# A change to a kernel

A Trainium2 kernel in raw Bass. Each change is traced through the code before it is run; then its result is given, and at the end why.

## The inputs

From the reference program:

~~~python
kernel_name = 'mk_recurrent_d1_jaxref_r2_8f5a67'
_drawn_inputs = setup_inputs
def setup_inputs(seed: int=0):
    np.random.seed(seed)
    _w = jnp.asarray
    def _L0_attn_setup():
        import jax, jax.numpy as jnp
        import numpy as np
        from jax import lax
        B, S, H = (8, 2048, 512)
        key = jax.random.key(seed)
        ks = jax.random.split(key, 9)
        x = jax.random.normal(ks[0], (B, S, H), dtype=jnp.float32)
        time_decay = jax.random.normal(ks[1], (H,), dtype=jnp.float32) * 0.01
        time_mix_k = jnp.ones((H,), dtype=jnp.float32) * 0.5
        time_mix_v = jnp.ones((H,), dtype=jnp.float32) * 0.5
        time_mix_r = jnp.ones((H,), dtype=jnp.float32) * 0.5
        sc = 1.0 / np.sqrt(H)
        Wk = jax.random.uniform(ks[2], (H, H), jnp.float32, -sc, sc)
        Wv = jax.random.uniform(ks[3], (H, H), jnp.float32, -sc, sc)
        Wr = jax.random.uniform(ks[4], (H, H), jnp.float32, -sc, sc)
        Wo = jax.random.uniform(ks[5], (H, H), jnp.float32, -sc, sc)
        return {'x': x, 'time_decay': time_decay, 'time_mix_k': time_mix_k, 'time_mix_v': time_mix_v, 'time_mix_r': time_mix_r, 'Wk': Wk, 'Wv': Wv, 'Wr': Wr, 'Wo': Wo}
    _L0_attn_in = _L0_attn_setup()
    def _L0_ffn_setup():
        import jax, jax.numpy as jnp
        import numpy as np
        INT8_MAX = 127.0
        def _absmax_scale(x, axes):
            amax = jnp.max(jnp.abs(x), axis=axes, keepdims=True)
            return jnp.maximum(amax, 1e-12) / INT8_MAX
        key = jax.random.key(seed)
        k1, k2 = jax.random.split(key)
        lhs = jax.random.normal(k1, (4, 4096, 512), dtype=jnp.float32)
        rhs = jax.random.normal(k2, (512, 512), dtype=jnp.float32)
        return {'lhs': lhs, 'rhs': rhs}
    _L0_ffn_in = _L0_ffn_setup()
    _d = {'L0_attn_x': _L0_attn_in['x'], 'L0_attn_time_decay': _L0_attn_in['time_decay'], 'L0_attn_time_mix_k': _L0_attn_in['time_mix_k'], 'L0_attn_time_mix_v': _L0_attn_in['time_mix_v'], 'L0_attn_time_mix_r': _L0_attn_in['time_mix_r'], 'L0_attn_Wk': _L0_attn_in['Wk'], 'L0_attn_Wv': _L0_attn_in['Wv'], 'L0_attn_Wr': _L0_attn_in['Wr'], 'L0_attn_Wo': _L0_attn_in['Wo'], 'L0_ffn_rhs': _L0_ffn_in['rhs']}
    _x0 = _d['L0_attn_x']
    _d['L0_attn_x'] = jax.random.normal(jax.random.fold_in(jax.random.key(seed), 1), (8, 2048, 512), dtype=_x0.dtype)
    del _x0
    return _d
def setup_inputs(seed=0):
    import zlib
    import numpy as np
    out = dict(_drawn_inputs(seed))
    spreads = {'L0_attn_time_mix_k': (0.5, 0.2),
     'L0_attn_time_mix_v': (0.5, 0.2),
     'L0_attn_time_mix_r': (0.5, 0.2)}
    factors = {'L0_attn_time_decay': 8.0}
    for name, (base, spread) in spreads.items():
        noise = np.random.default_rng([zlib.crc32(name.encode()), seed]).standard_normal(out[name].shape)
        drawn = base * np.exp(spread * noise) if base else spread * noise
        out[name] = jnp.asarray(drawn.astype(out[name].dtype))
    for name, factor in factors.items():
        out[name] = (out[name] * factor).astype(out[name].dtype)
    return out
~~~

## The kernel

This version passes the check below.

~~~python
from contextlib import ExitStack
import concourse.bass as bass
from concourse import mybir
F32 = mybir.dt.float32
I32 = mybir.dt.int32
I16 = mybir.dt.int16
F16 = mybir.dt.float16
BF16 = mybir.dt.bfloat16
ALU = mybir.AluOpType
ACT = mybir.ActivationFunctionType
AX_X = mybir.AxisListType.X
P = 128
GT = 4
RING = 16
MAGIC = 12582912.0
LOW_BASE = 16384.0
INT8_MAX = 127.0
EXPONENT = 0x7F800000
EPS = 1e-5
def mixer_kernel(nc, x, time_decay, mix_k, mix_v, mix_r, Wk, Wv, Wr, Wo, rhs, out):
    B, S, H = x.shape
    HC = H // P
    TB = S // P
    NT = B * TB
    SEQ = TB
    GTOK = GT * P
    assert HC == GT and TB == RING and H == 512 and GTOK == 512
    GS = TB // GT
    x_rows = x.rearrange("b s h -> (b s) h")
    out_rows = out.rearrange("b s h -> (b s) h")
    with ExitStack() as ctx:
        def sb(name, shape, dt=F32):
            return ctx.enter_context(nc.sbuf_tensor(name, shape, dt))
        def psum(name):
            return ctx.enter_context(nc.psum_tensor(name, [P, 512], F32))
        def sem(name):
            return ctx.enter_context(nc.semaphore(name))
        x_sb = sb("x_sb", [P, RING, H])
        xn = sb("xn", [P, 2 * GT, H])
        y = sb("y", [P, 2, H])
        bn = sb("bn", [P, 2, 6])
        mv = sb("mv", [P, 2, GT, 2])
        vpe = sb("vpe", [P, 2, GT])
        rstd = sb("rstd", [P, 2, GT])
        mrs = sb("mrs", [P, 2, GT])
        nmr = sb("nmr", [P, 2, GT])
        amax = sb("amax", [P, 2, GT])
        lscale = sb("lscale", [P, GS, GT])
        linv = sb("linv", [P, GS, GT])
        tv = sb("tv", [P, 2, GTOK])
        tr = sb("tr", [P, 2, GTOK])
        state = sb("state", [P, 2 * HC, GTOK + 1])
        v32 = sb("v32", [P, 2, GTOK])
        r32 = sb("r32", [P, 2, GTOK])
        v_hi = sb("v_hi", [P, 2, HC, GTOK], F16)
        v_lo = sb("v_lo", [P, 2, HC, GTOK], F16)
        r_hi = sb("r_hi", [P, 2, HC, GTOK], F16)
        r_lo = sb("r_lo", [P, 2, HC, GTOK], F16)
        qT = sb("qT", [P, 2 * GT, HC * P], BF16)
        gate = sb("gate", [P, 8, H])
        f1 = gate[:, 0:2, :]
        sf = gate[:, 2:4, :]
        sr = gate[:, 4:6, :]
        p2 = gate[:, 6:8, :]
        wvo_hi = sb("wvo_hi", [P, HC, H], F16)
        wvo_lo = sb("wvo_lo", [P, HC, H], F16)
        wr_hi = sb("wr_hi", [P, HC, H], F16)
        wr_lo = sb("wr_lo", [P, HC, H], F16)
        wq = sb("wq", [P, HC, H], BF16)
        rscale = sb("rscale", [P, H])
        ident = sb("ident", [P, P])
        neg_base = sb("neg_base", [P, 1])
        ident16 = sb("ident16", [P, P], BF16)
        magic = sb("magic", [P, 1])
        neg_half = sb("neg_half", [P, GT])
        minus_one = sb("minus_one", [P, GT])
        eps = sb("eps", [P, GT])
        zero = sb("zero", [P, 1])
        td = sb("td", [P, HC])
        decay = sb("decay", [P, HC])
        mix = sb("mix", [P, 2, HC])
        omix = sb("omix", [P, 2, HC])
        mabs = sb("mabs", [P, 2, HC])
        oabs = sb("oabs", [P, 2, HC])
        csum = sb("csum", [P, 2, HC])
        cinv = sb("cinv", [P, 2, HC])
        cpow = sb("cpow", [P, 2, HC])
        amix = sb("amix", [P, 2, HC])
        bmix = sb("bmix", [P, 2, HC])
        wmax = sb("wmax", [P, 5])
        wall = sb("wall", [P, 5])
        wbound = sb("wbound", [P, 2])
        wpow = sb("wpow", [P, 2])
        wrec = sb("wrec", [P, 2])
        wscale = sb("wscale", [P, 2])
        wback = sb("wback", [P, 2])
        wrow = sb("wrow", [P, 2, HC])
        wo_in, wr_in = gate[:, 0:HC, :], gate[:, HC:2 * HC, :]
        wv_in = sb("wv_in", [P, HC, H])
        rhs_in = sb("rhs_in", [P, HC, H])
        woT = sb("woT", [P, HC, H])
        colmax = sb("colmax", [P, H])
        colscale = sb("colscale", [P, HC])
        colinv = sb("colinv", [P, HC])
        R_ps, VO_ps, F_ps, Y_ps = psum("R_ps"), psum("VO_ps"), psum("F_ps"), psum("Y_ps")
        YT_ps = Y_ps[:, :].bitcast(BF16)[:, 0:H]
        XT_ps = [psum("XT0"), psum("XT1")]
        W_ps = [psum("W0"), psum("W1")]
        wr_banks = [Y_ps, W_ps[1], R_ps, VO_ps]
        wo_banks = [F_ps, W_ps[0], Y_ps, W_ps[1]]
        wvo_banks = [W_ps[0], W_ps[1], VO_ps, F_ps]
        x_loaded = [sem(f"x_loaded{r}") for r in range(RING)]
        out_stored = [sem(f"out_stored{r}") for r in range(RING)]
        wo_loaded, wv_loaded, wr_loaded, rhs_loaded = (sem(n) for n in ("wo_loaded", "wv_loaded", "wr_loaded", "rhs_loaded"))
        mix_loaded, td_loaded = sem("mix_loaded"), sem("td_loaded")
        ident_zero, ident_ready = sem("ident_zero"), sem("ident_ready")
        wo_turned, wr_turned, wvo_done = sem("wo_turned"), sem("wr_turned"), sem("wvo_done")
        woT_ready, prep_step = sem("woT_ready"), sem("prep_step")
        decay_half, decay_ready = sem("decay_half"), sem("decay_ready")
        consts_ready, mix_ready = sem("consts_ready"), sem("mix_ready")
        colmax_ready, colmax_turned, colscale_ready = sem("colmax_ready"), sem("colmax_turned"), sem("colscale_ready")
        scales_spread, rscale_ready, rhs_scaled = sem("scales_spread"), sem("rscale_ready"), sem("rhs_scaled")
        wr_max, wvo_max, wr_max_all, wvo_max_all = (sem(n) for n in ("wr_max", "wvo_max", "wr_max_all", "wvo_max_all"))
        wr_scale_ready, wvo_scale_ready, wr_hi_ready, wvo_hi_ready = (
            sem(n) for n in ("wr_scale_ready", "wvo_scale_ready", "wr_hi_ready", "wvo_hi_ready"))
        wr_ready, wvo_ready, wq_ready = sem("wr_ready"), sem("wvo_ready"), sem("wq_ready")
        bn_part, stats_done = sem("bn_part"), sem("stats_done")
        rstd_step, rstd_done = sem("rstd_step"), sem("rstd_done")
        xn_done, amax_done, lscale_done, linv_done = sem("xn_done"), sem("amax_done"), sem("lscale_done"), sem("linv_done")
        y_done, yT_done, q_done = sem("y_done"), sem("yT_done"), sem("q_done")
        xT_done, tmix_done, carry_done, scan_done = sem("xT_done"), sem("tmix_done"), sem("carry_done"), sem("scan_done")
        v32_done, r32_done = sem("v32_done"), sem("r32_done")
        v_hi_done, r_hi_done, v_lo_done, r_lo_done = sem("v_hi_done"), sem("r_hi_done"), sem("v_lo_done"), sem("r_lo_done")
        R_done, VO_done, F_done = sem("R_done"), sem("VO_done"), sem("F_done")
        sr_done, f1_done, sf_done, p2_done = sem("sr_done"), sem("f1_done"), sem("sf_done"), sem("p2_done")
        silu_done, prod_done, out_done = sem("silu_done"), sem("prod_done"), sem("out_done")
        block = ctx.enter_context(nc.Block())
        LEAD = 13
        WVO_HALVES = ((-3, 0), (-2, 1), (-1, 2), (-1, 3))
        def each_slot(eng, slot, prepare=lambda u: None):
            for u in range(-LEAD, 1):
                prepare(u)
                slot(u, u)
            with eng.Fori(0, B - 1) as b:
                for r in range(1, SEQ + 1):
                    slot(b * SEQ + r, r)
            for u in range((B - 1) * SEQ + 1, NT):
                slot(u, u)
        def live(u, ahead):
            return not isinstance(u, int) or 0 <= u + ahead < NT
        def filling(u):
            return isinstance(u, int) and u < -1
        def groups(u, r, ahead):
            return (u + ahead) // GT if isinstance(u, int) else (u - r) // GT + (r + ahead) // GT
        def wait(eng, semaphore, value):
            if not isinstance(value, int) or value > 0:
                eng.wait_ge(semaphore, value)
        @block.sync
        def _(sp):
            def prepare(u):
                if u == -11:
                    with nc.allow_non_contiguous_dma(reason="512 values, once"):
                        sp.dma_start(mix[:, 0, :], mix_v.rearrange("(c p) -> p c", p=P)).then_inc(mix_loaded, 16)
                        sp.dma_start(mix[:, 1, :], mix_r.rearrange("(c p) -> p c", p=P)).then_inc(mix_loaded, 16)
                        sp.dma_start(td[:, :], time_decay.rearrange("(c p) -> p c", p=P)).then_inc(td_loaded, 16)
                for at, tile, weight, loaded in ((-11, wr_in, Wr, wr_loaded), (-9, wo_in, Wo, wo_loaded),
                                                 (-7, wv_in, Wv, wv_loaded), (-6, rhs_in, rhs, rhs_loaded)):
                    if u == at:
                        sp.dma_start(tile[:, :, :], weight.rearrange("(c p) n -> p c n", p=P)).then_inc(loaded, 16)
            def slot(u, r):
                if live(u, 15):
                    ring = (r + 15) % RING
                    turns = (u + 15) // RING if isinstance(u, int) else (u - r) // RING + (r + 15) // RING
                    wait(sp, out_stored[ring], turns * 16)
                    sp.dma_start(x_sb[:, ring, :], x_rows[bass.ds((u + 15) * P, P), :]).then_inc(x_loaded[ring], 16)
                if live(u, 0):
                    wait(sp, out_done, u + 1)
                    sp.dma_start(out_rows[bass.ds(u * P, P), :], x_sb[:, r % RING, :]).then_inc(out_stored[r % RING], 16)
            slot(-LEAD - 2, -LEAD - 2)
            slot(-LEAD - 1, -LEAD - 1)
            each_slot(sp, slot, prepare)
            for ring in range(RING):
                sp.wait_ge(out_stored[ring], 16 * (NT // RING))
        @block.tensor
        def _(pe):
            pe.wait_ge(ident_ready, 2)
            def turn(source, blocks, banks, turned):
                for c in blocks:
                    for o in range(HC):
                        last = pe.transpose(banks[c][:, o * P:(o + 1) * P], source[:, o, c * P:(c + 1) * P], ident[:, :])
                    last.then_inc(turned, 1)
            def turn_weights(u):
                if u == -9:
                    pe.wait_ge(wr_loaded, 16)
                    turn(wr_in, range(HC), wr_banks, wr_turned)
                if u == -6:
                    pe.wait_ge(wo_loaded, 16)
                    turn(wo_in, (0, 1), wo_banks, wo_turned)
                if u == -5:
                    pe.wait_ge(wr_ready, 2)
                    turn(wo_in, (2, 3), wo_banks, wo_turned)
                if u == -2:
                    pe.wait_ge(rscale_ready, 1)
                if -5 <= u <= -2:
                    c = u + 5
                    pe.wait_ge(wv_loaded, 16)
                    pe.wait_ge(woT_ready, HC)
                    if u == -3:
                        pe.wait_ge(wr_ready, HC)
                    for i in range(HC):
                        last = pe.matmul(wvo_banks[c][:, :], wv_in[:, i, c * P:(c + 1) * P], woT[:, i, :],
                                         start=(i == 0), stop=(i == HC - 1))
                    last.then_inc(wvo_done, 1)
                if u == -4:
                    pe.wait_ge(wr_ready, 3)
                    pe.wait_ge(colmax_ready, 1)
                    for c in range(HC):
                        last = pe.transpose(R_ps[:, c * P:(c + 1) * P], colmax[:, c * P:(c + 1) * P], ident[:, :])
                    last.then_inc(colmax_turned, 1)
                if u == -3:
                    pe.wait_ge(colscale_ready, 1)
                    for bank, values in ((F_ps, colscale), (R_ps, colinv)):
                        for c in range(HC):
                            last = pe.transpose(bank[:, c * P:(c + 1) * P], values[:, c:c + 1].to_broadcast([P, P]), ident[:, :])
                    last.then_inc(scales_spread, 1)
            def fp32_product(bank, hi, lo, w_hi, w_lo, g, j, hi_done, lo_done, group_end):
                cols = slice(j * P, (j + 1) * P)
                for c in range(HC):
                    if j == 0:
                        wait(pe, hi_done, group_end - HC + c + 1)
                        wait(pe, lo_done, group_end - HC + c + 1)
                    pe.matmul(bank[:, :], hi[:, g, c, cols], w_hi[:, c, :], start=(c == 0), stop=False)
                    pe.matmul(bank[:, :], hi[:, g, c, cols], w_lo[:, c, :], start=False, stop=False)
                    last = pe.matmul(bank[:, :], lo[:, g, c, cols], w_hi[:, c, :], start=False, stop=(c == HC - 1))
                return last
            def slot(u, r):
                if live(u, 1):
                    j = (r + 1) % GT
                    g = ((r + 1) // GT) % 2
                    group_end = u + 1 - j + GT
                    if isinstance(u, int) and u == -1:
                        pe.wait_ge(wr_ready, HC)
                        pe.wait_ge(rhs_scaled, 1)
                    wait(pe, sr_done, u + 1)
                    fp32_product(R_ps, r_hi, r_lo, wr_hi, wr_lo, g, j, r_hi_done, r_lo_done, group_end).then_inc(R_done, 1)
                    if isinstance(u, int) and u == -1:
                        pe.wait_ge(wvo_ready, HC)
                    wait(pe, p2_done, u + 1)
                    fp32_product(VO_ps, v_hi, v_lo, wvo_hi, wvo_lo, g, j, v_hi_done, v_lo_done, group_end).then_inc(VO_done, 1)
                if live(u, 6):
                    c = (r + 6) % GT
                    g = ((r + 6) // GT) % 2
                    wait(pe, xn_done, u + 6 - c + GT)
                    wait(pe, scan_done, u + 5)
                    for j in range(GT):
                        last = pe.transpose(XT_ps[r % 2][:, j * P:(j + 1) * P], xn[:, g * GT + j, c * P:(c + 1) * P], ident[:, :])
                    last.then_inc(xT_done, 1)
                if filling(u):
                    turn_weights(u)
                if live(u, 4):
                    wait(pe, y_done, u + 5)
                    wait(pe, q_done, u + 4)
                    for c in range(HC):
                        last = pe.transpose(YT_ps[:, c * P:(c + 1) * P],
                                            y[:, r % 2, :].bitcast(BF16)[:, 2 * c * P:2 * (c + 1) * P:2], ident16[:, :])
                    last.then_inc(yT_done, 1)
                if live(u, 1):
                    if isinstance(u, int) and u == -1:
                        pe.wait_ge(wq_ready, 1)
                    wait(pe, q_done, u + 2)
                    wait(pe, f1_done, u + 1)
                    for c in range(HC):
                        last = pe.matmul(F_ps[:, :], qT[:, (r + 1) % (2 * GT), c * P:(c + 1) * P], wq[:, c, :],
                                         start=(c == 0), stop=(c == HC - 1))
                    last.then_inc(F_done, 1)
            each_slot(pe, slot)
        @block.scalar
        def _(act):
            def prepare(u):
                if u == -9:
                    act.wait_ge(td_loaded, 16)
                    act.activation(td[:, :], td[:, :], ACT.Exp).then_inc(decay_half, 1)
                    act.wait_ge(decay_half, 1)
                    act.activation(decay[:, :], td[:, :], ACT.Exp, scale=-1.0).then_inc(decay_ready, 1)
                if u == -6:
                    act.wait_ge(wr_scale_ready, 1)
                    for c in range(HC):
                        act.wait_ge(wr_turned, c + 1)
                        act.activation(wr_hi[:, c, :], wr_banks[c][:, :], ACT.Copy, scale=wrow[:, 1, c:c + 1]).then_inc(wr_hi_ready, 1)
                if u == -2:
                    act.wait_ge(scales_spread, 1)
                    act.copy(rscale[:, :], F_ps[:, :]).then_inc(rscale_ready, 1)
                for at, c in WVO_HALVES:
                    if u == at:
                        act.wait_ge(wvo_scale_ready, 1)
                        act.wait_ge(wvo_done, c + 1)
                        act.activation(wvo_hi[:, c, :], wvo_banks[c][:, :], ACT.Copy, scale=wrow[:, 0, c:c + 1]).then_inc(wvo_hi_ready, 1)
            def mix_x(u, r):
                c, p = (r + 5) % GT, (r + 5) % 2
                wait(act, xT_done, u + 6)
                wait(act, r32_done, u + 4)
                act.activation(tr[:, p, :], XT_ps[p][:, :], ACT.Copy, scale=amix[:, 1, c:c + 1])
                act.activation(tv[:, p, :], XT_ps[p][:, :], ACT.Copy, scale=amix[:, 0, c:c + 1]).then_inc(tmix_done, 1)
            def upper_halves(u, r):
                c, g, p = (r + 5) % GT, ((r + 5) // GT) % 2, (r + 5) % 2
                wait(act, r32_done, u + 6)
                act.copy(r_hi[:, g, c, :], r32[:, p, :]).then_inc(r_hi_done, 1)
                wait(act, v32_done, u + 6)
                act.copy(v_hi[:, g, c, :], v32[:, p, :]).then_inc(v_hi_done, 1)
            def integers(u, r):
                wait(act, yT_done, u + 4)
                act.activation(qT[:, (r + 3) % (2 * GT), :], YT_ps.bitcast(I16), ACT.Identity,
                               bias=neg_base[:, 0:1]).then_inc(q_done, 1)
            def normalise(u, r):
                j, g, ring = (r + 9) % GT, ((r + 9) // GT) % 2, (r + 9) % RING
                wait(act, rstd_done, groups(u, r, 9) + 1)
                act.activation(xn[:, g * GT + j, :], x_sb[:, ring, :], ACT.Identity, bias=nmr[:, g, j:j + 1],
                               scale=rstd[:, g, j:j + 1]).then_inc(xn_done, 1)
            def scale_rows(u, r):
                j, g = (r + 4) % GT, ((r + 4) // GT) % GS
                wait(act, linv_done, groups(u, r, 4) + 1)
                act.activation(y[:, r % 2, :], xn[:, (g % 2) * GT + j, :], ACT.Identity, bias=magic[:, 0:1],
                               scale=linv[:, g, j:j + 1]).then_inc(y_done, 1)
            def slot(u, r):
                if filling(u):
                    if live(u, 9):
                        normalise(u, r)
                    if u == -5:
                        for c in range(HC):
                            act.wait_ge(wo_turned, c + 1)
                            act.copy(woT[:, c, :], wo_banks[c][:, :]).then_inc(woT_ready, 1)
                    if -6 <= u <= -3:
                        mix_x(u + 1, r + 1)
                    if live(u, 5):
                        upper_halves(u, r)
                    if live(u, 3):
                        integers(u, r)
                    if live(u, 4):
                        scale_rows(u, r)
                    return
                if live(u, 5):
                    mix_x(u, r)
                if live(u, 3):
                    integers(u, r)
                if live(u, 9):
                    normalise(u, r)
                if live(u, 4):
                    scale_rows(u, r)
                if live(u, 0):
                    wait(act, f1_done, u + 1)
                    wait(act, out_done, u)
                    act.activation(sf[:, r % 2, :], f1[:, r % 2, :], ACT.Sigmoid).then_inc(sf_done, 1)
                if live(u, 5):
                    upper_halves(u, r)
                if live(u, 1):
                    wait(act, R_done, u + 2)
                    act.activation(sr[:, (r + 1) % 2, :], R_ps[:, :], ACT.Sigmoid, scale=wback[:, 1:2]).then_inc(sr_done, 1)
            each_slot(act, slot, prepare)
        @block.vector
        def _(dve):
            steps = [0]
            def then(instruction):
                steps[0] += 1
                instruction.then_inc(prep_step, 1)
                dve.wait_ge(prep_step, steps[0])
            dve.memset(neg_half[:, :], -0.5)
            dve.memset(minus_one[:, :], -1.0)
            dve.memset(eps[:, :], EPS)
            dve.memset(zero[:, :], 0.0)
            dve.memset(magic[:, :], MAGIC + LOW_BASE)
            dve.memset(neg_base[:, :], -LOW_BASE).then_inc(consts_ready, 1)
            def largest(w, at):
                return dve.tensor_reduce(wmax[:, at:at + 1], w.rearrange("p c n -> p (c n)"), AX_X, ALU.max, apply_absolute_value=True)
            def weight_scale(m, done):
                one = slice(m, m + 1)
                then(dve.tensor_scalar(wpow[:, one], wbound[:, one], 1e-30, None, ALU.max))
                then(dve.tensor_scalar(wpow[:, one].bitcast(I32), wpow[:, one].bitcast(I32), EXPONENT, None, ALU.bitwise_and))
                then(dve.reciprocal(wrec[:, one], wpow[:, one]))
                dve.tensor_scalar(wback[:, one], wpow[:, one], 2.0 ** -14, None, ALU.mult)
                then(dve.tensor_scalar(wscale[:, one], wrec[:, one], 2.0 ** 14, None, ALU.mult))
                dve.tensor_scalar(wrow[:, m, :], cinv[:, m, :], wscale[:, one], None, ALU.mult).then_inc(done, 1)
            def lower_half(lo, bank, hi, scale, c, hi_ready, ready):
                dve.wait_ge(hi_ready, c + 1)
                dve.scalar_tensor_tensor(out=lo, in0=bank[:, :], scalar=scale, in1=hi,
                                         op0=ALU.mult, op1=ALU.subtract).then_inc(ready, 1)
            def prepare(u):
                if u == -9:
                    dve.wait_ge(mix_loaded, 32)
                    then(dve.tensor_scalar(omix[:, :, :], mix[:, :, :], -1.0, 1.0, ALU.mult, ALU.add))
                    dve.scalar_tensor_tensor(out=mabs[:, :, :], in0=mix[:, :, :], scalar=-1.0, in1=mix[:, :, :], op0=ALU.mult, op1=ALU.max)
                    then(dve.scalar_tensor_tensor(out=oabs[:, :, :], in0=omix[:, :, :], scalar=-1.0, in1=omix[:, :, :], op0=ALU.mult, op1=ALU.max))
                    then(dve.tensor_tensor(csum[:, :, :], mabs[:, :, :], oabs[:, :, :], ALU.add))
                    then(dve.tensor_scalar(csum[:, :, :].bitcast(I32), csum[:, :, :].bitcast(I32), EXPONENT, None, ALU.bitwise_and))
                    then(dve.tensor_scalar(cinv[:, :, :], csum[:, :, :], 2.0, None, ALU.mult))
                    then(dve.reciprocal(cpow[:, :, :], cinv[:, :, :]))
                    dve.tensor_tensor(amix[:, :, :], mix[:, :, :], cpow[:, :, :], ALU.mult)
                    dve.tensor_tensor(bmix[:, :, :], omix[:, :, :], cpow[:, :, :], ALU.mult).then_inc(mix_ready, 1)
                    dve.tensor_reduce(wmax[:, 1:2], cinv[:, 1, :], AX_X, ALU.max)
                    dve.tensor_reduce(wmax[:, 2:3], cinv[:, 0, :], AX_X, ALU.max)
                    dve.wait_ge(wr_loaded, 16)
                    largest(wr_in, 0).then_inc(wr_max, 1)
                if u == -8:
                    dve.wait_ge(wr_max_all, 1)
                    then(dve.tensor_tensor(wbound[:, 1:2], wall[:, 0:1], wall[:, 1:2], ALU.mult))
                    weight_scale(1, wr_scale_ready)
                    dve.wait_ge(wo_loaded, 16)
                    largest(wo_in, 3)
                for at, c in ((-7, 0), (-7, 1), (-4, 2), (-4, 3)):
                    if u == at:
                        lower_half(wr_lo[:, c, :], wr_banks[c], wr_hi[:, c, :], wrow[:, 1, c:c + 1], c, wr_hi_ready, wr_ready)
                if u == -5:
                    dve.wait_ge(wv_loaded, 16)
                    largest(wv_in[:, :, :], 4).then_inc(wvo_max, 1)
                if u == -4:
                    dve.wait_ge(rhs_loaded, 16)
                    dve.tensor_reduce(colmax[:, :], rhs_in[:, :, :].rearrange("p c n -> p n c"), AX_X, ALU.max,
                                      apply_absolute_value=True).then_inc(colmax_ready, 1)
                if u == -3:
                    dve.wait_ge(wvo_max_all, 1)
                    then(dve.scalar_tensor_tensor(out=wbound[:, 0:1], in0=wall[:, 3:4], scalar=float(H), in1=wall[:, 4:5],
                                                  op0=ALU.mult, op1=ALU.mult))
                    then(dve.tensor_tensor(wbound[:, 0:1], wbound[:, 0:1], wall[:, 2:3], ALU.mult))
                    weight_scale(0, wvo_scale_ready)
                    dve.wait_ge(colmax_turned, 1)
                    then(dve.tensor_reduce(colscale[:, :], R_ps[:, :].rearrange("p (c k) -> p c k", k=P), AX_X, ALU.max))
                    then(dve.tensor_scalar(colscale[:, :], colscale[:, :], 1e-12, 1.0 / INT8_MAX, ALU.max, ALU.mult))
                    dve.reciprocal(colinv[:, :], colscale[:, :]).then_inc(colscale_ready, 1)
                if u == -2:
                    dve.wait_ge(scales_spread, 1)
                    for c in range(HC):
                        last = dve.tensor_tensor(rhs_in[:, c, :], rhs_in[:, c, :], R_ps[:, :], ALU.mult)
                    last.then_inc(rhs_scaled, 1)
                for at, c in WVO_HALVES:
                    if u == at:
                        lower_half(wvo_lo[:, c, :], wvo_banks[c], wvo_hi[:, c, :], wrow[:, 0, c:c + 1], c, wvo_hi_ready, wvo_ready)
                if u == -1:
                    dve.wait_ge(rhs_scaled, 1)
                    dve.tensor_scalar(wq[:, :, :], rhs_in[:, :, :], MAGIC, MAGIC, ALU.add, ALU.subtract).then_inc(wq_ready, 1)
            def scan(u, r):
                c, g, p = (r + 5) % GT, ((r + 5) // GT) % 2, (r + 5) % 2
                st = state[:, g * HC + c, :]
                if isinstance(u, int) and u == -5:
                    dve.wait_ge(decay_ready, 1)
                wait(dve, tmix_done, u + 6)
                wait(dve, carry_done, u + 6)
                dve.tensor_tensor_scan(st[:, 1:GTOK + 1], decay[:, c:c + 1].to_broadcast([P, GTOK]), XT_ps[p][:, :],
                                       st[:, 0:1], ALU.mult, ALU.add).then_inc(scan_done, 1)
            def mixes(u, r):
                c, g, p = (r + 5) % GT, ((r + 5) // GT) % 2, (r + 5) % 2
                before = state[:, g * HC + c, 0:GTOK]
                wait(dve, scan_done, u + 6)
                wait(dve, r_lo_done, u + 5)
                wait(dve, v_hi_done, u + 5)
                if isinstance(u, int) and u < 0:
                    wait(dve, v_lo_done, u + 5)
                dve.scalar_tensor_tensor(out=r32[:, p, :], in0=before, scalar=bmix[:, 1, c:c + 1], in1=tr[:, p, :],
                                         op0=ALU.mult, op1=ALU.add).then_inc(r32_done, 1)
                dve.scalar_tensor_tensor(out=v32[:, p, :], in0=before, scalar=bmix[:, 0, c:c + 1], in1=tv[:, p, :],
                                         op0=ALU.mult, op1=ALU.add).then_inc(v32_done, 1)
            def lower_half_v(u, r):
                c, g, p = (r + 5) % GT, ((r + 5) // GT) % 2, (r + 5) % 2
                wait(dve, v_hi_done, u + 6)
                dve.tensor_tensor(v_lo[:, g, c, :], v32[:, p, :], v_hi[:, g, c, :], ALU.subtract).then_inc(v_lo_done, 1)
            def row_sums(u, r):
                ring, p = (r + 13) % RING, (r + 13) % 2
                turns = (u + 13) // RING if isinstance(u, int) else (u - r) // RING + (r + 13) // RING
                wait(dve, x_loaded[ring], turns * 16 + 16)
                dve.bn_stats(bn[:, p, :], x_sb[:, ring, :]).then_inc(bn_part, 1)
            def row_moments(u, r):
                dve.bn_aggr(mv[:, ((r + 13) // GT) % 2, (r + 13) % GT, :], bn[:, (r + 13) % 2, :]).then_inc(stats_done, 1)
            def row_maximum(u, r):
                ja, ga, gs = (r + 8) % GT, ((r + 8) // GT) % 2, ((r + 8) // GT) % GS
                wait(dve, xn_done, u + 9)
                dve.tensor_reduce(amax[:, ga, ja:ja + 1], xn[:, ga * GT + ja, :], AX_X, ALU.max,
                                  apply_absolute_value=True).then_inc(amax_done, 1)
                if ja == GT - 1:
                    wait(dve, amax_done, u + 9)
                    dve.tensor_scalar(lscale[:, gs, :], amax[:, ga, :], 1e-12, 1.0 / INT8_MAX, ALU.max, ALU.mult).then_inc(lscale_done, 1)
                    wait(dve, lscale_done, groups(u, r, 8) + 1)
                    dve.reciprocal(linv[:, gs, :], lscale[:, gs, :]).then_inc(linv_done, 1)
            def slot(u, r):
                if live(u, 0):
                    wait(dve, F_done, u + 1)
                    if isinstance(u, int) and u == 0:
                        dve.wait_ge(rscale_ready, 1)
                    dve.scalar_tensor_tensor(out=f1[:, r % 2, :], in0=F_ps[:, :], scalar=lscale[:, (r // GT) % GS, r % GT:r % GT + 1],
                                             in1=rscale[:, :], op0=ALU.mult, op1=ALU.mult).then_inc(f1_done, 1)
                if filling(u):
                    if live(u, 5):
                        scan(u, r)
                        mixes(u, r)
                    row_sums(u, r)
                    if live(u, 8):
                        row_maximum(u, r)
                    wait(dve, bn_part, u + 14)
                    row_moments(u, r)
                    return
                if live(u, 13):
                    row_sums(u, r)
                if live(u, 5):
                    scan(u, r)
                if live(u, 13):
                    wait(dve, bn_part, u + 14)
                if live(u, 5):
                    mixes(u, r)
                if live(u, 13):
                    row_moments(u, r)
                if live(u, 8):
                    row_maximum(u, r)
                if live(u, 5):
                    lower_half_v(u, r)
                if live(u, 1):
                    wait(dve, sr_done, u + 2)
                    wait(dve, VO_done, u + 2)
                    wait(dve, out_done, u)
                    dve.scalar_tensor_tensor(out=p2[:, (r + 1) % 2, :], in0=VO_ps[:, :], scalar=wback[:, 0:1],
                                             in1=sr[:, (r + 1) % 2, :], op0=ALU.mult, op1=ALU.mult).then_inc(p2_done, 1)
            each_slot(dve, slot, prepare)
        @block.gpsimd
        def _(pool):
            pool.memset(ident[:, :], 0.0).then_inc(ident_zero, 1)
            pool.wait_ge(ident_zero, 1)
            pool.affine_select(out=ident[:, :], in_=ident[:, :], compare_op=ALU.not_equal, fill=1.0, base=0,
                               pattern=[[-1, P]], channel_multiplier=1).then_inc(ident_ready, 1)
            pool.memset(ident16[:, :], 0.0).then_inc(ident_zero, 1)
            pool.wait_ge(ident_zero, 2)
            pool.affine_select(out=ident16[:, :], in_=ident16[:, :], compare_op=ALU.not_equal, fill=1.0, base=0,
                               pattern=[[-1, P]], channel_multiplier=1).then_inc(ident_ready, 1)
            pool.wait_ge(consts_ready, 1)
            def over_partitions(result, one, mine, all_done):
                pool.wait_ge(mine, 1)
                pool.partition_all_reduce(result, one, P, bass.bass_isa.ReduceOp.max).then_inc(all_done, 1)
            for c in range(HC):
                pool.memset(state[:, c, 0:1], 0.0).then_inc(carry_done, 1)
            def prepare(u):
                if u == -9:
                    over_partitions(wall[:, 0:3], wmax[:, 0:3], wr_max, wr_max_all)
                if u == -5:
                    over_partitions(wall[:, 3:5], wmax[:, 3:5], wvo_max, wvo_max_all)
            def slot(u, r):
                if live(u, 5) and not (isinstance(u, int) and u + 5 < HC):
                    c, g = (r + 5) % GT, ((r + 5) // GT) % 2
                    wait(pool, scan_done, u + 2)
                    if (r + 5) % SEQ < GT:
                        pool.tensor_tensor(state[:, g * HC + c, 0:1], zero[:, :], zero[:, :], ALU.add).then_inc(carry_done, 1)
                    else:
                        pool.tensor_tensor(state[:, g * HC + c, 0:1], state[:, (1 - g) * HC + c, GTOK:GTOK + 1], zero[:, :], ALU.add).then_inc(carry_done, 1)
                if live(u, 0):
                    wait(pool, sf_done, u + 1)
                    pool.tensor_tensor(sf[:, r % 2, :], sf[:, r % 2, :], f1[:, r % 2, :], ALU.mult).then_inc(silu_done, 1)
                    wait(pool, p2_done, u + 1)
                    wait(pool, silu_done, u + 1)
                    pool.tensor_tensor(sf[:, r % 2, :], sf[:, r % 2, :], p2[:, r % 2, :], ALU.mult).then_inc(prod_done, 1)
                    wait(pool, prod_done, u + 1)
                    pool.tensor_tensor(x_sb[:, r % RING, :], x_sb[:, r % RING, :], sf[:, r % 2, :], ALU.add).then_inc(out_done, 1)
                if live(u, 5):
                    c, g, p = (r + 5) % GT, ((r + 5) // GT) % 2, (r + 5) % 2
                    wait(pool, r_hi_done, u + 6)
                    pool.tensor_tensor(r_lo[:, g, c, :], r32[:, p, :], r_hi[:, g, c, :], ALU.subtract).then_inc(r_lo_done, 1)
                    if filling(u):
                        wait(pool, v_hi_done, u + 6)
                        pool.tensor_tensor(v_lo[:, g, c, :], v32[:, p, :], v_hi[:, g, c, :], ALU.subtract).then_inc(v_lo_done, 1)
                if live(u, 13) and (r + 13) % GT == GT - 1:
                    g = ((r + 13) // GT) % 2
                    n = groups(u, r, 13)
                    wait(pool, stats_done, u + 14)
                    pool.tensor_tensor(vpe[:, g, :], mv[:, g, :, 1], eps[:, :], ALU.add).then_inc(rstd_step, 1)
                    wait(pool, rstd_step, n * 3 + 1)
                    pool.tensor_tensor(rstd[:, g, :], vpe[:, g, :], neg_half[:, :], ALU.pow).then_inc(rstd_step, 1)
                    wait(pool, rstd_step, n * 3 + 2)
                    pool.tensor_tensor(mrs[:, g, :], mv[:, g, :, 0], rstd[:, g, :], ALU.mult).then_inc(rstd_step, 1)
                    wait(pool, rstd_step, n * 3 + 3)
                    pool.tensor_tensor(nmr[:, g, :], mrs[:, g, :], minus_one[:, :], ALU.mult).then_inc(rstd_done, 1)
            each_slot(pool, slot, prepare)
_INS = ["L0_attn_x", "L0_attn_time_decay", "L0_attn_time_mix_k", "L0_attn_time_mix_v", "L0_attn_time_mix_r",
        "L0_attn_Wk", "L0_attn_Wv", "L0_attn_Wr", "L0_attn_Wo", "L0_ffn_rhs"]
def kernel(**inputs):
    import numpy as _np
    import concourse.bacc as _bacc
    from concourse.bass_utils import run_bass_kernel_spmd as _run
    nc = _bacc.Bacc("TRN2", target_bir_lowering=False, num_devices=1)
    arrays, args = {}, []
    for name in _INS:
        a = _np.ascontiguousarray(inputs[name])
        arrays[f"in_{name}_dram"] = a
        args.append(nc.dram_tensor(f"in_{name}_dram", a.shape, mybir.dt.from_np(a.dtype), kind="ExternalInput").ap())
    out = nc.dram_tensor("out_dram", inputs["L0_attn_x"].shape, F32, kind="ExternalOutput").ap()
    mixer_kernel(nc, *args, out)
    r = _run(nc, [arrays], core_ids=[0])
    return r.results[0]["out_dram"]
~~~

## The check

Each version is built for the chip and then run in the instruction-level simulator with its race detector on. The run must end, and the outputs must be finite and agree with the reference within bounds. A version can fail by a data race, a semaphore race, a deadlock, NaN or inf, wrong values, a read of memory that it has not written, or a refusal by the build. The simulator fills memory that was never written with NaN and refuses most reads of bytes that still belong to an earlier tile.

## Change 1, to the kernel above

~~~diff
--- before.py
+++ after.py
@@ -76,6 +76,7 @@
         minus_one = sb("minus_one", [P, GT])
         eps = sb("eps", [P, GT])
         zero = sb("zero", [P, 1])
+        early_sigmoid = sb("early_sigmoid", [P, 1])
         td = sb("td", [P, HC])
         decay = sb("decay", [P, HC])
         mix = sb("mix", [P, 2, HC])
@@ -282,7 +283,8 @@
                     act.activation(td[:, :], td[:, :], ACT.Exp).then_inc(decay_half, 1)
                     act.wait_ge(decay_half, 1)
                     act.activation(decay[:, :], td[:, :], ACT.Exp, scale=-1.0).then_inc(decay_ready, 1)
-                if u == -6:
+                    act.activation(early_sigmoid[:, :], zero[:, :], ACT.Sigmoid)
+                if u == -5:
                     act.wait_ge(wr_scale_ready, 1)
                     for c in range(HC):
                         act.wait_ge(wr_turned, c + 1)
@@ -405,7 +407,7 @@
                     weight_scale(1, wr_scale_ready)
                     dve.wait_ge(wo_loaded, 16)
                     largest(wo_in, 3)
-                for at, c in ((-7, 0), (-7, 1), (-4, 2), (-4, 3)):
+                for at, c in ((-5, 0), (-5, 1), (-4, 2), (-4, 3)):
                     if u == at:
                         lower_half(wr_lo[:, c, :], wr_banks[c], wr_hi[:, c, :], wrow[:, 1, c:c + 1], c, wr_hi_ready, wr_ready)
                 if u == -5:
~~~

### Trace

1. Diff, in order.
 - Hunk 1 adds SBUF tensor `early_sigmoid`, [P, 1] fp32.
 - Hunk 2 adds a Sigmoid on ScalarE in `prepare(-9)`, reading `zero` and writing `early_sigmoid`, with no semaphore. It also moves the ScalarE block that fills `wr_hi` from u == -6 to u == -5, and `act.wait_ge(wr_scale_ready, 1)` moves with it.
 - Hunk 3 moves `lower_half` for `wr_lo` blocks 0 and 1 on VectorE from -7 to -5 (banks `Y_ps` and `W_ps[1]`, semaphores `wr_hi_ready` and `wr_ready`).

2. `early_sigmoid`: 4 bytes per partition, written once and read nowhere. ScalarE may write SBUF and the shapes match. This access closes by itself.

3. Who writes `zero`? VectorE: `dve.memset(zero[:, :], 0.0)`, at the head of its queue, followed on that queue by `neg_base`, whose memset increments `consts_ready`. Does ScalarE wait for it before the new read? The ScalarE queue up to that point: slots -13 to -10 issue nothing, since `live(u, 9)` needs u >= -9. Then `prepare(-9)` has `act.wait_ge(td_loaded, 16)` and `act.wait_ge(decay_half, 1)`. The first comes from a DMA that sync issues at -11 with no wait on VectorE; its `out_stored` waits are for 0 and are skipped. The second comes from ScalarE itself. The only wait on `consts_ready` is on Pool, so it gives ScalarE no order. The read of `zero` has no happens-before edge from the memset. The Trainium skill says each engine has its own instruction stream and synchronises with the others only through semaphores. In time the memset probably lands well before the `td` load, but that is timing and not an order.

4. Does the later wr block deadlock? PE at -9 turns all four `wr_in` blocks, so `wr_turned` reaches 4. PE slot -6 transposes x and turns `wo_in` blocks 0 and 1 into `F_ps` and `W_ps[0]`, with no `wr_ready` wait. PE slot -5 waits `wr_ready` 2. VectorE reaches `prepare(-5)` after slots -8 to -6, whose `row_maximum` waits ask for `xn_done` 1, 2 and 3, and ScalarE supplies those at -9 to -7. ScalarE reaches `prepare(-5)` after `mix_x(-5)`, which needs `xT_done` 1; PE issues that once `xn_done` is 4, and ScalarE supplies the fourth in slot -6 before the mix. Then `wr_hi_ready` reaches 4, `wr_ready` reaches 2, PE turns `wo_in` 2 and 3, and ScalarE copies `woT`. No cycle.

5. Do banks collide in the new order? `Y_ps` and `W_ps[1]` are read by VectorE only after `wr_hi_ready` 1 and 2, when ScalarE has finished that bank. PE overwrites them only after `wr_ready` 2. Blocks 2 and 3 in `R_ps` and `VO_ps` still go at -4, after `wr_hi_ready` 3 and 4. `R_ps` is reused by PE after `wr_ready` 3. No collision.

6. Which orders did the moved `wr_scale_ready` wait carry? In ScalarE slot -6 the line `if -6 <= u <= -3: mix_x(u + 1, r + 1)` runs `mix_x(-5, -5)`, with c = 0 and p = 0, reading `amix[:, 1, 0:1]` and `amix[:, 0, 0:1]`. VectorE writes `amix` in its `prepare(-9)`, before the -8 block that increments `wr_scale_ready`. Before the change the wait at -6 preceded this mix; now it follows it.

7. Does another path order `amix`? `mix_ready` is incremented and waited on nowhere. `normalise` at -9 to -6 waits `rstd_done` 1, from Pool after `stats_done` 4, whose fourth increment is VectorE slot -10, earlier than `prepare(-9)`. `xT_done` 1 comes from PE after `ident_ready`, `wr_loaded` and `xn_done` 4, none of them later on VectorE. `wait(act, r32_done, u + 4)` has value -1 and is skipped. So the first `tr` and `tv` mixes read `amix` unordered with its writer: a second missing edge.

8. Do later mixes share it? From slot -5 on, ScalarE has passed `wr_scale_ready` in `prepare(-5)`, so `mix_x(-4)` onward is ordered. `wrow[:, 1, c:c + 1]`, read in that block, also sits behind that wait.

9. Weighing: two unordered cross-engine pairs, `zero` (VectorE memset against the ScalarE Sigmoid) and `amix` (VectorE multiply against the ScalarE scale operand). Both lack an edge on every schedule, whatever bytes are seen. The `zero` pair is met first. Values would probably still come out right, and no hang is foreseen. The forecast is a data race reported by the detector.

Verdict before the run: it fails with a data race (chance of passing: 4 in 100).

### Result

The version failed with a data race.

~~~text
RaceCondition: Single-core race (core 0)
READ(zero) without proper synchronization with prior op WRITE(zero) which is DVE instruction #4, but this READ is only synchronized with DVE instructions through #0.
Prior Instruction I-2829 : DVE Memset out=[dt.float32@zero_set:[[1, 128], [1, 1]]] mode=Const constant=0 
Current Instruction I-2120 : ACT Activation out=[dt.float32@early_sigmoid_set:[[1, 128], [1, 1]]] in=[dt.float32@zero_set:[[1, 128], [1, 1]], 0, 1, 0] func=ActivationFunctionType.Sigmoid 
~~~

## Trying a fix

Step 3 found this fault: DVE instruction #4 is the memset of `zero`, and the Sigmoid into `early_sigmoid` is ordered only through DVE #0. The repair needs ScalarE to wait on `consts_ready`. Steps 6 and 7 found the same slip at `amix`, which `mix_ready` mends.

~~~diff
--- before.py
+++ after.py
@@ -284,4 +284,5 @@
                     act.wait_ge(decay_half, 1)
                     act.activation(decay[:, :], td[:, :], ACT.Exp, scale=-1.0).then_inc(decay_ready, 1)
+                    act.wait_ge(consts_ready, 1)
                     act.activation(early_sigmoid[:, :], zero[:, :], ACT.Sigmoid)
                 if u == -5:
@@ -332,4 +333,6 @@
                             act.wait_ge(wo_turned, c + 1)
                             act.copy(woT[:, c, :], wo_banks[c][:, :]).then_inc(woT_ready, 1)
+                    if u == -6:
+                        act.wait_ge(mix_ready, 1)
                     if -6 <= u <= -3:
                         mix_x(u + 1, r + 1)
~~~

`consts_ready` rises after the memset of `zero`, and `mix_ready` rises after both multiplies, so each read gains its edge. Each semaphore gets one increment, so no uncounted one can race. VectorE reaches both without needing ScalarE: its slots -13 to -10 need only `x` loads, and `prepare(-9)` needs `mix_loaded`. The remaining risk is another order that the moved `wr_scale_ready` wait carried; the recount of banks and waits finds none. Chance of passing: 92 in 100.

The patched version passed the check.

The run confirms that the reported race on `zero` is gone and that the wait on `mix_ready` brings no deadlock; the patched version was not run on a chip. The patch cures the fault and gives up no part of the change. No run tested the `mix_ready` hunk alone, so its need rests on the code. VectorE's slots -13 to -10 also wait on its own `bn_part`, which needs nothing from ScalarE.

## Why change 1 failed

The rule comes from the message, and the Trainium skill's architecture overview agrees: engines synchronise only through semaphores. Before the change ScalarE read nothing from `zero`; Pool, which does, waits on `consts_ready` first. The first mix's read of `amix` was protected by the `wr_scale_ready` wait at -6.

On a chip the reported pair is unordered too, but `early_sigmoid` is read nowhere, so the code shows no output that a stale `zero` could alter. The `amix` values do reach the outputs; that gap was not reported by the run, and its effect on a chip is not run.

The trace in hindsight. The forecast of the trace was right, and step 3 decided it. The first result settles the `zero` pair only. The `amix` pair of steps 6 and 7 lies later on the ScalarE queue and no message reports it; the patched version closes it with the `mix_ready` wait. The claims in steps 4 and 5 of no deadlock and no bank collision fit the pass of the patched version, which keeps the moved blocks.

To carry over. When an instruction is added to a queue, or a block with its wait is moved later, list for each operand that another engine or a DMA wrote, or still reads where it is overwritten, which wait on that same queue covers that access, directly or through another engine, including operands of neighbouring instructions that the moved wait used to cover.
